# A change to a kernel

A Trainium2 kernel in Tile for eight cores. Each change is traced through the code before it is run; then its result is given, and at the end why.

## The inputs

From the reference program:

~~~python
kernel_name = 'mk_prb_d1_jaxref_r8_ec6bf3'
_drawn_inputs = setup_float32
def setup_float32(seed: int=0):
    np.random.seed(seed)
    _w = jnp.asarray
    def _L0_attn_setup():
        import jax, jax.numpy as jnp
        import numpy as np
        import math
        EMB = 128
        HEADS = 16
        B, S = (2, 256)
        key = jax.random.key(0)
        k_x, k_wq, k_bq, k_wu, k_bu = jax.random.split(key, 5)
        lim = 1.0 / math.sqrt(EMB)
        x = jax.random.normal(k_x, (B, S, EMB), dtype=jnp.float32)
        wq = jax.random.uniform(k_wq, (EMB, EMB), jnp.float32, -lim, lim)
        bq = jax.random.uniform(k_bq, (EMB,), jnp.float32, -lim, lim)
        wu = jax.random.uniform(k_wu, (EMB, EMB), jnp.float32, -lim, lim)
        bu = jax.random.uniform(k_bu, (EMB,), jnp.float32, -lim, lim)
        return {'x': x, 'wq': wq, 'bq': bq, 'wu': wu, 'bu': bu}
    _L0_attn_in = _L0_attn_setup()
    def _L0_ffn_setup():
        import jax, jax.numpy as jnp
        import numpy as np
        D_IN, D_HID = (128, 512)
        def _ternary(key, shape):
            return jax.random.randint(key, shape, -1, 2).astype(jnp.float32)
        def _tlin(x, w, s):
            return jnp.einsum('bsi,oi->bso', x, w) * s
        key = jax.random.key(0)
        ks = jax.random.split(key, 12)
        inv = lambda fan: 1.0 / np.sqrt(fan).astype(np.float32)
        return {'x': jax.random.normal(ks[0], (4, 256, D_IN), dtype=jnp.float32), 'w1_w': _ternary(ks[1], (D_HID, D_IN)), 'w1_s': jax.random.uniform(ks[2], (D_HID,), dtype=jnp.float32) * inv(D_IN), 'w2_w': _ternary(ks[3], (D_HID, D_IN)), 'w2_s': jax.random.uniform(ks[4], (D_HID,), dtype=jnp.float32) * inv(D_IN), 'h1_w': _ternary(ks[5], (D_HID, D_HID)), 'h1_s': jax.random.uniform(ks[6], (D_HID,), dtype=jnp.float32) * inv(D_HID), 'h2_w': _ternary(ks[7], (D_HID, D_HID)), 'h2_s': jax.random.uniform(ks[8], (D_HID,), dtype=jnp.float32) * inv(D_HID), 'w3_w': _ternary(ks[9], (D_IN, D_HID)), 'w3_s': jax.random.uniform(ks[10], (D_IN,), dtype=jnp.float32) * inv(D_HID)}
    _L0_ffn_in = _L0_ffn_setup()
    _d = {'L0_attn_x': _L0_attn_in['x'], 'L0_attn_wq': _L0_attn_in['wq'], 'L0_attn_bq': _L0_attn_in['bq'], 'L0_attn_wu': _L0_attn_in['wu'], 'L0_attn_bu': _L0_attn_in['bu'], 'L0_ffn_w1_w': _L0_ffn_in['w1_w'], 'L0_ffn_w1_s': _L0_ffn_in['w1_s'], 'L0_ffn_w2_w': _L0_ffn_in['w2_w'], 'L0_ffn_w2_s': _L0_ffn_in['w2_s'], 'L0_ffn_h1_w': _L0_ffn_in['h1_w'], 'L0_ffn_h1_s': _L0_ffn_in['h1_s'], 'L0_ffn_h2_w': _L0_ffn_in['h2_w'], 'L0_ffn_h2_s': _L0_ffn_in['h2_s'], 'L0_ffn_w3_w': _L0_ffn_in['w3_w'], 'L0_ffn_w3_s': _L0_ffn_in['w3_s']}
    _x0 = _d['L0_attn_x']
    _d['L0_attn_x'] = jax.random.normal(jax.random.fold_in(jax.random.key(0), 1), (32, 256, 128), dtype=_x0.dtype)
    del _x0
    return _d
def setup_float32(seed=0):
    import zlib
    import numpy as np
    out = dict(_drawn_inputs(seed))
    spreads = {}
    factors = {}
    for name, (base, spread) in spreads.items():
        noise = np.random.default_rng([zlib.crc32(name.encode()), seed]).standard_normal(out[name].shape)
        drawn = base * np.exp(spread * noise) if base else spread * noise
        out[name] = jnp.asarray(drawn.astype(out[name].dtype))
    for name, factor in factors.items():
        out[name] = (out[name] * factor).astype(out[name].dtype)
    return out
def setup_inputs():
    return {k: jnp.asarray(v).astype(jnp.bfloat16) for k, v in setup_float32(0).items()}
~~~

## The kernel

This version passes the check below.

~~~python
from contextlib import ExitStack
from concourse import mybir
from concourse.masks import make_identity
F32 = mybir.dt.float32
BF = mybir.dt.bfloat16
AF = mybir.ActivationFunctionType
OP = mybir.AluOpType
AX = mybir.AxisListType
ET = mybir.EngineType
def input_shard_spec():
    return {"L0_attn_x": (("core_a", "core_b", "hbm"), None, None)}
def kernel(tc, ins, outs):
    with ExitStack() as st:
        _body(tc, ins, outs, st)
def _body(tc, ins, outs, st):
    nc = tc.nc
    out = outs[0]
    x_d = ins["L0_attn_x"]
    sb = st.enter_context(tc.sbuf_pool(name="sb", bufs=1))
    pp = st.enter_context(tc.sbuf_pool(name="pp", bufs=3))
    psS = st.enter_context(tc.psum_pool(name="psS", bufs=3))
    psM = st.enter_context(tc.psum_pool(name="psM", bufs=1))
    st.enter_context(tc.manual_schedule(engines={ET.PE, ET.Activation, ET.DVE, ET.SP}))
    def sbt(name, shape, dt=BF):
        return sb.tile(shape, dt, name=name)
    def big():
        return psS.tile([128, 2, 512], F32, name="S")
    M0 = psM.tile([128, 512], F32, name="M0")
    M1 = psM.tile([128, 512], F32, name="M1")
    slots = [M0[:, 0:256], M0[:, 256:512], M1[:, 256:512]]
    sidx = [0]
    def slot():
        sidx[0] += 1
        return slots[sidx[0] % 3]
    xs = sbt("xs", [128, 4, 2, 128])
    xv = x_d.rearrange("b (p a) e -> p b a e", a=2)
    nc.sync.dma_start(out=xs[:, 0:2], in_=xv[:, 0:2])
    nc.scalar.dma_start(out=xs[:, 2:4], in_=xv[:, 2:4])
    sv = sbt("sv", [128, 4, 4])
    for i, k in enumerate(["w1_s", "w2_s", "h1_s", "h2_s"]):
        nc.scalar.dma_start(out=sv[:, i, :], in_=ins["L0_ffn_" + k].rearrange("(p c) -> p c", c=4))
    zz = sbt("zz", [128, 512])
    nc.vector.memset(zz[:], 0.0)
    bq4 = sbt("bq4", [128, 16])
    nc.vector.memset(bq4[:], 0.0)
    eps = sbt("eps", [128, 1], F32)
    nc.vector.memset(eps[:], 1e-5)
    wqz = sbt("wqz", [128, 16, 32])
    nc.vector.memset(wqz[:], 0.0)
    w1n = sbt("w1n", [128, 4, 128])
    nc.sync.dma_start(out=w1n[:], in_=ins["L0_ffn_w1_w"].rearrange("(p c) i -> p c i", c=4))
    wqn = sbt("wqn", [128, 128])
    nc.sync.dma_start(out=wqn[:], in_=ins["L0_attn_wq"][:, :])
    w2n = sbt("w2n", [128, 4, 128])
    nc.sync.dma_start(out=w2n[:], in_=ins["L0_ffn_w2_w"].rearrange("(p c) i -> p c i", c=4))
    bqT = ins["L0_attn_bq"].rearrange("(j d) -> d j", d=8)
    for r in range(4):
        nc.sync.dma_start(out=bq4[32 * r:32 * r + 8, :], in_=bqT)
    h1n = sbt("h1n", [128, 4, 512])
    nc.sync.dma_start(out=h1n[:], in_=ins["L0_ffn_h1_w"].rearrange("(p c) i -> p c i", c=4))
    wun = sbt("wun", [128, 128])
    nc.sync.dma_start(out=wun[:], in_=ins["L0_attn_wu"][:, :])
    h2n = sbt("h2n", [128, 4, 512])
    nc.sync.dma_start(out=h2n[:], in_=ins["L0_ffn_h2_w"].rearrange("(p c) i -> p c i", c=4))
    w3n = sbt("w3n", [128, 512])
    nc.sync.dma_start(out=w3n[:], in_=ins["L0_ffn_w3_w"][:, :])
    ident = sbt("ident", [128, 128])
    make_identity(nc, ident[:])
    I32 = sbt("I32", [128, 4, 8])
    nc.gpsimd.tensor_copy(I32[:], ident[:].rearrange("p (x q) -> p x q", x=4)[:, :, 0:8])
    sf = sbt("sf", [128, 4, 4], F32)
    nc.gpsimd.tensor_copy(sf[:], sv[:])
    ws = [sbt("w1s", [128, 4, 128]), sbt("w2s", [128, 4, 128]), sbt("h1s", [128, 4, 512]), sbt("h2s", [128, 4, 512])]
    def wscale(i, src):
        for c in range(4):
            nc.gpsimd.tensor_scalar(out=ws[i][:, c, :], in0=src[:, c, :], scalar1=sf[:, i, c:c + 1], scalar2=None, op0=OP.mult)
    wscale(0, w1n)
    wscale(1, w2n)
    Vsb = sbt("Vsb", [128, 16, 2, 4, 9])
    nc.gpsimd.memset(Vsb[:, :, :, :, 8:9], 1.0)
    wscale(2, h1n)
    s3b = sbt("s3b", [128, 128])
    nc.gpsimd.dma_start(out=s3b[:], in_=ins["L0_ffn_w3_s"].rearrange("(o e) -> o e", o=1).to_broadcast([128, 128]))
    bub = sbt("bub", [128, 128])
    nc.gpsimd.dma_start(out=bub[:], in_=ins["L0_attn_bu"].rearrange("(o e) -> o e", o=1).to_broadcast([128, 128]))
    wscale(3, h2n)
    wur = sbt("wur", [128, 4, 4, 4, 8])
    wv = wun[:].rearrange("e (h b j d) -> e h j b d", h=2, b=4, j=2)
    for h in range(2):
        for jj in range(2):
            nc.gpsimd.tensor_copy(wur[:, 2 * h + jj], wv[:, h, jj].rearrange("e b (o d) -> e b o d", o=1).to_broadcast([128, 4, 4, 8]))
    resid = sbt("resid", [128, 8, 128], F32)
    nc.gpsimd.tensor_tensor(out=resid[:], in0=xs[:].rearrange("p b a e -> p (b a) e"),
                            in1=bub[:].rearrange("p (o e) -> p o e", o=1).to_broadcast([128, 8, 128]), op=OP.add)
    wt = big()
    def warm(n):
        for _ in range(n):
            nc.tensor.matmul(wt[:, 0, :], lhsT=zz[:, 0:128], rhs=zz[:], start=True, stop=True, skip_group_check=True)
    st6 = sbt("st6", [128, 8, 6], F32)
    mv = sbt("mv", [128, 8, 2], F32)
    sd = sbt("sd", [128, 8], F32)
    rstd = sbt("rstd", [128, 8], F32)
    nb = sbt("nb", [128, 8], F32)
    xn = sbt("xn", [128, 8, 128])
    xT = sbt("xT", [128, 1024])
    w12T = sbt("w12T", [128, 8, 128])
    def stats(i):
        nc.vector.bn_stats(out=st6[:, i, :], in_=xs[:, i // 2, i % 2, :])
    def aggr(hf):
        for i in range(4 * hf, 4 * hf + 4):
            nc.vector.bn_aggr(out=mv[:, i, :], in_=st6[:, i, :])
    def rs(hf):
        s4 = slice(4 * hf, 4 * hf + 4)
        nc.vector.reciprocal(out=rstd[:, s4], in_=sd[:, s4])
        nc.vector.scalar_tensor_tensor(out=nb[:, s4], in0=mv[:, s4, 0], scalar=-1.0, in1=rstd[:, s4], op0=OP.mult, op1=OP.mult)
    def sq(hf):
        s4 = slice(4 * hf, 4 * hf + 4)
        nc.scalar.activation(out=sd[:, s4], in_=mv[:, s4, 1], func=AF.Sqrt, bias=eps[:, 0:1])
    def nrm_v(i):
        nc.vector.tensor_scalar(out=xn[:, i, :], in0=xs[:, i // 2, i % 2, :], scalar1=mv[:, i, 0:1],
                                scalar2=rstd[:, i:i + 1], op0=OP.subtract, op1=OP.mult)
    def nrm_a(i):
        nc.scalar.activation(out=xn[:, i, :], in_=xs[:, i // 2, i % 2, :], func=AF.Identity, scale=rstd[:, i:i + 1], bias=nb[:, i:i + 1])
    def tr_mm(tv, srcs):
        for q, sr in enumerate(srcs):
            nc.tensor.transpose(tv[:, q * 128:q * 128 + 128], sr, ident[:])
    def bf(ap):
        return ap.bitcast(BF)
    xb = bf(M1[:])
    wb = bf(M0[:])
    warm(6)
    tr_mm(wb[:, 0:512], [ws[0][:, c, :] for c in range(4)])
    tr_mm(xb[:, 0:128], [wqn[:]])
    warm(2)
    tr_mm(wb[:, 512:1024], [ws[1][:, c, :] for c in range(4)])
    for i in range(4):
        stats(i)
    aggr(0)
    sq(0)
    stats(4)
    stats(5)
    nc.scalar.copy(wqz[:, :, 0:8], xb[:, 0:128].rearrange("p (j d) -> p j d", d=8))
    rs(0)
    nrm_v(0)
    nrm_v(1)
    nc.scalar.copy(w12T[:, 0:4].rearrange("p c o -> p (c o)"), wb[:, 0:512])
    nrm_a(2)
    nrm_a(3)
    stats(6)
    stats(7)
    aggr(1)
    sq(1)
    tr_mm(xb[:, 256:768], [xn[:, i, :] for i in range(4)])
    rs(1)
    nc.vector.tensor_copy(xT[:, 0:512], xb[:, 256:768])
    nrm_v(4)
    nrm_v(5)
    nrm_a(6)
    nrm_a(7)
    KX = sbt("KX", [128, 16, 16, 16])
    sil = sbt("sil", [128, 4, 1024])
    hT = sbt("hT", [128, 4, 1024])
    def q_piece(jq):
        ps = big()
        pv = ps[:].rearrange("k t (j y q) -> k (t j) y q", j=2, y=16)
        for jj in range(4):
            for r in range(4):
                nc.tensor.matmul(pv[32 * r:32 * r + 32, jj].rearrange("k y (a q) -> k y a q", a=2), lhsT=wqz[:, 4 * jq + jj, :],
                                 rhs=xT[:, 256 * r:256 * r + 256].rearrange("k (a y q) -> k y a q", a=2, y=16),
                                 start=True, stop=True, skip_group_check=True)
        nc.vector.tensor_tensor(out=KX[:, :, 4 * jq:4 * jq + 4].rearrange("k y j q -> k j y q"), in0=pv,
                                in1=bq4[:, 4 * jq:4 * jq + 4].rearrange("k (j o q) -> k j o q", o=1, q=1).to_broadcast([128, 4, 16, 16]), op=OP.add)
    ab = [M0, M1]
    def a_piece(u):
        hf, c = u // 4, u % 4
        ps = ab[u % 2]
        cs = slice(512 * hf, 512 * hf + 512)
        nc.tensor.matmul(ps[:], lhsT=w12T[:, c, :], rhs=xT[:, cs], start=True, stop=True, skip_group_check=True)
        nc.scalar.activation(out=sil[:, c, cs], in_=ps[:], func=AF.Silu)
    def b_piece(c, k):
        cs = slice(256 * k, 256 * k + 256)
        ps = slot()
        nc.tensor.matmul(ps, lhsT=w12T[:, 4 + c, :], rhs=xT[:, cs], start=True, stop=True, skip_group_check=True)
        nc.vector.tensor_tensor(out=hT[:, c, cs], in0=ps, in1=sil[:, c, cs], op=OP.mult)
    def v_piece(y4):
        ps = slot()
        for y in range(4):
            for h in range(2):
                o = (2 * y + h) * 32
                nc.tensor.matmul(ps[:, o:o + 32], lhsT=KX[:, y4 + y, 8 * h:8 * h + 8].rearrange("k j q -> k (j q)"),
                                 rhs=I32[:].rearrange("p x i -> p (x i)"), start=True, stop=True, skip_group_check=True)
        nc.vector.tensor_copy(Vsb[:, y4:y4 + 4, :, :, 0:8].rearrange("p y h x i -> p (y h x) i"),
                              ps.rearrange("p (k i) -> p k i", i=8))
    SC = 1.0 / (128.0 ** 0.5)
    On = sbt("On", [128, 16, 2, 4, 8])
    OT = sbt("OT", [128, 2, 4, 16, 8])
    rec = sbt("rec", [128, 16, 8], F32)
    pre = sbt("pre", [128, 4, 1024])
    g1 = sbt("g1", [128, 4, 1024])
    g2 = sbt("g2", [128, 4, 1024])
    Ps = {}
    def fill(y):
        Ss = [big(), big()]
        for h in range(2):
            for r in range(4):
                nc.tensor.matmul(Ss[r // 2][:, r % 2, 256 * h:256 * h + 256],
                                 lhsT=KX[32 * r:32 * r + 32, y, 8 * h:8 * h + 8].rearrange("k j q -> k (j q)"),
                                 rhs=KX[32 * r:32 * r + 32, y].rearrange("k j q -> k (j q)"), start=True, stop=True, skip_group_check=True)
        P = pp.tile([128, 4, 2, 256], BF, name="P")
        Ps[y] = (P, Ss)
    def expo(y, rp):
        P, Ss = Ps[y]
        nc.scalar.activation(out=P[:, 2 * rp:2 * rp + 2].rearrange("p r h q -> p (r h q)"), in_=Ss[rp][:].rearrange("p r q -> p (r q)"),
                             func=AF.Exp, scale=SC)
    def av(y, rp):
        P, _ = Ps[y]
        pov = M1[:, 0:216].rearrange("p (y h x i) -> p y h x i", y=3, h=2, x=4)
        for r in (2 * rp, 2 * rp + 1):
            for hq in range(2):
                for h in range(2):
                    nc.tensor.matmul(pov[:, y % 3, hq, r, :], lhsT=P[:, r, h, 128 * hq:128 * hq + 128], rhs=Vsb[:, y, h, r, :],
                                     start=h == 0, stop=h == 1, skip_group_check=True)
    def norm(y0, n):
        pk = M1[:, 0:72 * n].rearrange("p (k i) -> p k i", i=9)
        rk = rec[:, y0:y0 + n].rearrange("p y k -> p (y k)")
        nc.vector.reciprocal(out=rk, in_=pk[:, :, 8])
        nc.vector.tensor_tensor(out=On[:, y0:y0 + n].rearrange("p y h x d -> p (y h x) d"), in0=pk[:, :, 0:8],
                                in1=rk.rearrange("p (k o) -> p k o", o=1).to_broadcast([128, 8 * n, 8]), op=OP.mult)
        for hq in range(2):
            nc.vector.transpose(out=OT[:, hq, :, y0:y0 + n].rearrange("p k y q -> p y k q"),
                                in_=On[:, y0:y0 + n, hq].rearrange("p y x d -> p y (x d)"))
    def h1_piece(k, co):
        cs = slice(256 * k, 256 * k + 256)
        ps = slot()
        for ci in range(4):
            nc.tensor.matmul(ps, lhsT=h1T[:, 4 * co + ci, :], rhs=hT[:, ci, cs], start=ci == 0, stop=ci == 3, skip_group_check=True)
        nc.vector.tensor_copy(pre[:, co, cs], ps)
    h1T = sbt("h1T", [128, 16, 128])
    h2T = sbt("h2T", [128, 16, 128])
    w3T = sbt("w3T", [128, 4, 128])
    WUZ = sbt("WUZ", [128, 4, 4, 128])
    mx = sbt("mx", [128, 4], F32)
    def hw_tr(dst, src, co):
        tv = bf(slot())
        tr_mm(tv, [src[:, co, :].rearrange("p (q c) -> p c q", c=4)[:, ci, :] for ci in range(4)])
        nc.vector.tensor_copy(dst[:, 4 * co:4 * co + 4].rearrange("p c o -> p (c o)"), tv)
    def w3_tr():
        tv = bf(slot())
        tr_mm(tv, [w3n[:].rearrange("p (q c) -> p c q", c=4)[:, ci, :] for ci in range(4)])
        nc.vector.tensor_tensor(out=w3T[:], in0=tv.rearrange("p (c o) -> p c o", c=4),
                                in1=s3b[:].rearrange("p (c o) -> p c o", c=1).to_broadcast([128, 4, 128]), op=OP.mult)
    def wu_tr(k2):
        if k2 == 0:
            nc.vector.tensor_reduce(out=mx[:], in_=ident[:].rearrange("p (b x d) -> p x b d", b=4, x=4), axis=AX.XY, op=OP.add)
        ps = slot()
        for k in range(2):
            nc.tensor.matmul(ps[:, k * 128:k * 128 + 128], lhsT=wur[:, 2 * k2 + k].rearrange("e b x d -> e (b x d)"), rhs=ident[:],
                             start=True, stop=True, skip_group_check=True)
        for xq in range(4):
            nc.vector.tensor_scalar(out=WUZ[:, 2 * k2:2 * k2 + 2, xq, :], in0=ps.rearrange("p (k e) -> p k e", k=2), scalar1=mx[:, xq:xq + 1],
                                    scalar2=None, op0=OP.mult)
    a_piece_0 = M0
    tr_mm(xb[:, 0:512], [xn[:, i, :] for i in range(4, 8)])
    nc.scalar.copy(w12T[:, 4:8].rearrange("p c o -> p (c o)"), wb[:, 512:1024])
    nc.vector.tensor_copy(xT[:, 512:1024], xb[:, 0:512])
    a_piece(0)
    q_piece(0)
    a_piece(1)
    q_piece(1)
    a_piece(2)
    q_piece(2)
    a_piece(3)
    a_piece(4)
    q_piece(3)
    a_piece(5)
    a_piece(6)
    a_piece(7)
    v_piece(0)
    fill(0)
    for k in range(4):
        hw_tr(h1T, ws[2], k)
    for c in range(4):
        b_piece(c, 0)
    v_piece(4)
    L = lambda f, *a: (lambda: f(*a))
    jobs = {y: [] for y in range(16)}
    for n in range(16):
        jobs[min(n, 15)].append(L(h1_piece, n // 4, n % 4))
        if n < 12:
            jobs[n].append(L(b_piece, n % 4, 1 + n // 4))
    jobs[4].append(L(v_piece, 8))
    jobs[7].append(L(v_piece, 12))
    for k in range(4):
        jobs[6 + 2 * k].append(L(hw_tr, h2T, ws[3], k))
    jobs[13].append(w3_tr)
    jobs[14].append(L(wu_tr, 0))
    jobs[15].append(L(wu_tr, 1))
    for y in range(16):
        expo(y, 0)
        expo(y, 1)
        if y + 1 < 16:
            fill(y + 1)
        av(y, 0)
        js = jobs.get(y, [])
        half = (len(js) + 1) // 2
        for j in js[:half]:
            j()
        av(y, 1)
        for j in js[half:]:
            j()
        if y % 3 == 2 or y == 15:
            norm(y - y % 3, y % 3 + 1)
    Yt = big()
    yb = sbt("yb", [128, 4, 2, 128])
    evs = [sbt("ev%d" % k, [128, 8, 256]) for k in range(4)]
    with tc.collective(replica_groups=[list(range(8))], shared_outs=[e[:] for e in evs], sems=4) as cc:
        for k in range(4):
            cs = slice(256 * k, 256 * k + 256)
            nc.scalar.activation(out=g1[:, :, cs], in_=pre[:, :, cs], func=AF.Gelu)
        for a in range(2):
            for k in range(4):
                nc.tensor.matmul(Yt[:, a, :], lhsT=OT[:, k // 2, 2 * (k % 2) + a].rearrange("p y q -> p (y q)"),
                                 rhs=WUZ[:, k].rearrange("p x e -> p (x e)"), start=k == 0, stop=False, skip_group_check=True)
        Hs = {}
        def h2_mm(k):
            cs = slice(256 * k, 256 * k + 256)
            H = Hs[k] = big()
            for co in range(4):
                for ci in range(4):
                    nc.tensor.matmul(H[:, co // 2, 256 * (co % 2):256 * (co % 2) + 256], lhsT=h2T[:, 4 * co + ci, :], rhs=g1[:, ci, cs],
                                     start=ci == 0, stop=ci == 3, skip_group_check=True)
            nc.scalar.activation(out=g2[:, :, cs], in_=H[:].rearrange("p t (c q) -> p (t c) q", c=2), func=AF.Gelu)
        def fin(k):
            for a in range(2):
                for ci in range(4):
                    nc.tensor.matmul(Yt[:, a, 128 * k:128 * k + 128], lhsT=g2[:, ci, 256 * k + 128 * a:256 * k + 128 * a + 128],
                                     rhs=w3T[:, ci, :], start=False, stop=ci == 3, skip_group_check=True)
            nc.vector.tensor_tensor(out=yb[:, k], in0=Yt[:, :, 128 * k:128 * k + 128], in1=resid[:, 2 * k:2 * k + 2], op=OP.add)
            cc.remote_dma_broadcast_einops(evs[k][:], yb[:, k].rearrange("p a e -> p (a e)"), remote_sem=cc.sems[k], repeat="R p f -> S p R f")
        h2_mm(0)
        h2_mm(1)
        fin(0)
        h2_mm(2)
        fin(1)
        h2_mm(3)
        fin(2)
        fin(3)
        for k in range(4):
            cc.wait_inc(cc.sems[k], 16, acquire=[evs[k][:]])
    ov = out.rearrange("(R b) (p a) e -> p R b (a e)", R=8, a=2)
    for k in range(4):
        nc.sync.dma_start(out=ov[:, :, k, :], in_=evs[k][:])
~~~

## The check

Each version is built for the chip and then run in the instruction-level simulator with its race detector on. The run must end, and the outputs must be finite and agree with the reference within bounds. A version can fail by a data race, a semaphore race, a deadlock, NaN or inf, wrong values, a read of memory that it has not written, or a refusal by the build. The simulator fills memory that was never written with NaN and refuses most reads of bytes that still belong to an earlier tile. Tile gives a tile its slot at its first write; tiles of one tag take their slots in the order in which the code first writes them, while other ready work may be reordered; a deadlock over slots is found when the kernel is built.

## Change 1, to the kernel above

~~~diff
--- before.py
+++ after.py
@@ -19,19 +19,20 @@
     sb = st.enter_context(tc.sbuf_pool(name="sb", bufs=1))
     pp = st.enter_context(tc.sbuf_pool(name="pp", bufs=3))
     psS = st.enter_context(tc.psum_pool(name="psS", bufs=3))
-    psM = st.enter_context(tc.psum_pool(name="psM", bufs=1))
-    st.enter_context(tc.manual_schedule(engines={ET.PE, ET.Activation, ET.DVE, ET.SP}))
+    psM = st.enter_context(tc.psum_pool(name="psM", bufs=2))
+    st.enter_context(tc.manual_schedule(engines={ET.PE, ET.Activation, ET.DVE, ET.SP, ET.Pool}))
     def sbt(name, shape, dt=BF):
         return sb.tile(shape, dt, name=name)
     def big():
         return psS.tile([128, 2, 512], F32, name="S")
-    M0 = psM.tile([128, 512], F32, name="M0")
-    M1 = psM.tile([128, 512], F32, name="M1")
-    slots = [M0[:, 0:256], M0[:, 256:512], M1[:, 256:512]]
-    sidx = [0]
-    def slot():
-        sidx[0] += 1
-        return slots[sidx[0] % 3]
+    def bank():
+        return psM.tile([128, 512], F32, name="M")
+    cur = [None]
+    def slot(first=False):
+        if first:
+            cur[0] = bank()
+            return cur[0][:, 0:256]
+        return cur[0][:, 256:512]
     xs = sbt("xs", [128, 4, 2, 128])
     xv = x_d.rearrange("b (p a) e -> p b a e", a=2)
     nc.sync.dma_start(out=xs[:, 0:2], in_=xv[:, 0:2])
@@ -68,22 +69,17 @@
     make_identity(nc, ident[:])
     I32 = sbt("I32", [128, 4, 8])
     nc.gpsimd.tensor_copy(I32[:], ident[:].rearrange("p (x q) -> p x q", x=4)[:, :, 0:8])
-    sf = sbt("sf", [128, 4, 4], F32)
-    nc.gpsimd.tensor_copy(sf[:], sv[:])
-    ws = [sbt("w1s", [128, 4, 128]), sbt("w2s", [128, 4, 128]), sbt("h1s", [128, 4, 512]), sbt("h2s", [128, 4, 512])]
-    def wscale(i, src):
-        for c in range(4):
-            nc.gpsimd.tensor_scalar(out=ws[i][:, c, :], in0=src[:, c, :], scalar1=sf[:, i, c:c + 1], scalar2=None, op0=OP.mult)
-    wscale(0, w1n)
-    wscale(1, w2n)
     Vsb = sbt("Vsb", [128, 16, 2, 4, 9])
     nc.gpsimd.memset(Vsb[:, :, :, :, 8:9], 1.0)
-    wscale(2, h1n)
     s3b = sbt("s3b", [128, 128])
     nc.gpsimd.dma_start(out=s3b[:], in_=ins["L0_ffn_w3_s"].rearrange("(o e) -> o e", o=1).to_broadcast([128, 128]))
     bub = sbt("bub", [128, 128])
     nc.gpsimd.dma_start(out=bub[:], in_=ins["L0_attn_bu"].rearrange("(o e) -> o e", o=1).to_broadcast([128, 128]))
-    wscale(3, h2n)
+    sf = sbt("sf", [128, 4, 4], F32)
+    nc.gpsimd.tensor_copy(sf[:], sv[:])
+    h2s = sbt("h2s", [128, 4, 512])
+    for c in range(4):
+        nc.gpsimd.tensor_scalar(out=h2s[:, c, :], in0=h2n[:, c, :], scalar1=sf[:, 3, c:c + 1], scalar2=None, op0=OP.mult)
     wur = sbt("wur", [128, 4, 4, 4, 8])
     wv = wun[:].rearrange("e (h b j d) -> e h j b d", h=2, b=4, j=2)
     for h in range(2):
@@ -126,13 +122,14 @@
             nc.tensor.transpose(tv[:, q * 128:q * 128 + 128], sr, ident[:])
     def bf(ap):
         return ap.bitcast(BF)
-    xb = bf(M1[:])
-    wb = bf(M0[:])
+    xb = bf(wt[:, 1, :])
+    wb = bf(bank()[:])
+    xc = bf(bank()[:])
     warm(6)
-    tr_mm(wb[:, 0:512], [ws[0][:, c, :] for c in range(4)])
+    tr_mm(wb[:, 0:512], [w1n[:, c, :] for c in range(4)])
     tr_mm(xb[:, 0:128], [wqn[:]])
     warm(2)
-    tr_mm(wb[:, 512:1024], [ws[1][:, c, :] for c in range(4)])
+    tr_mm(wb[:, 512:1024], [w2n[:, c, :] for c in range(4)])
     for i in range(4):
         stats(i)
     aggr(0)
@@ -150,9 +147,9 @@
     stats(7)
     aggr(1)
     sq(1)
-    tr_mm(xb[:, 256:768], [xn[:, i, :] for i in range(4)])
+    tr_mm(xc[:, 0:512], [xn[:, i, :] for i in range(4)])
     rs(1)
-    nc.vector.tensor_copy(xT[:, 0:512], xb[:, 256:768])
+    nc.vector.tensor_copy(xT[:, 0:512], xc[:, 0:512])
     nrm_v(4)
     nrm_v(5)
     nrm_a(6)
@@ -160,30 +157,31 @@
     KX = sbt("KX", [128, 16, 16, 16])
     sil = sbt("sil", [128, 4, 1024])
     hT = sbt("hT", [128, 4, 1024])
-    def q_piece(jq):
-        ps = big()
-        pv = ps[:].rearrange("k t (j y q) -> k (t j) y q", j=2, y=16)
-        for jj in range(4):
+    def q_mm(pv, ph, j0, n):
+        for jj in range(n):
             for r in range(4):
-                nc.tensor.matmul(pv[32 * r:32 * r + 32, jj].rearrange("k y (a q) -> k y a q", a=2), lhsT=wqz[:, 4 * jq + jj, :],
-                                 rhs=xT[:, 256 * r:256 * r + 256].rearrange("k (a y q) -> k y a q", a=2, y=16),
+                nc.tensor.matmul(pv[32 * r:32 * r + 32, jj].rearrange("k y (a q) -> k y a q", a=2), lhsT=wqz[:, j0 + jj, :],
+                                 rhs=xT[:, 256 * r:256 * r + 256].rearrange("k (a y q) -> k y a q", a=2, y=16)[:, 8 * ph:8 * ph + 8],
                                  start=True, stop=True, skip_group_check=True)
-        nc.vector.tensor_tensor(out=KX[:, :, 4 * jq:4 * jq + 4].rearrange("k y j q -> k j y q"), in0=pv,
-                                in1=bq4[:, 4 * jq:4 * jq + 4].rearrange("k (j o q) -> k j o q", o=1, q=1).to_broadcast([128, 4, 16, 16]), op=OP.add)
-    ab = [M0, M1]
+        nc.vector.tensor_tensor(out=KX[:, 8 * ph:8 * ph + 8, j0:j0 + n].rearrange("k y j q -> k j y q"), in0=pv,
+                                in1=bq4[:, j0:j0 + n].rearrange("k (j o q) -> k j o q", o=1, q=1).to_broadcast([128, n, 8, 16]), op=OP.add)
+    def q_piece(jh):
+        q_mm(big()[:].rearrange("k t (j y q) -> k (t j) y q", j=4, y=8), 0, 8 * jh, 8)
+    def q_late(jq, first=False):
+        q_mm(bank()[:].rearrange("k (j y q) -> k j y q", j=4, y=8), 1, 4 * jq, 4)
     def a_piece(u):
         hf, c = u // 4, u % 4
-        ps = ab[u % 2]
+        ps = bank()
         cs = slice(512 * hf, 512 * hf + 512)
         nc.tensor.matmul(ps[:], lhsT=w12T[:, c, :], rhs=xT[:, cs], start=True, stop=True, skip_group_check=True)
-        nc.scalar.activation(out=sil[:, c, cs], in_=ps[:], func=AF.Silu)
-    def b_piece(c, k):
+        nc.scalar.activation(out=sil[:, c, cs], in_=ps[:], func=AF.Silu, scale=sf[:, 0, c:c + 1])
+    def b_piece(c, k, first=False):
         cs = slice(256 * k, 256 * k + 256)
-        ps = slot()
+        ps = slot(first)
         nc.tensor.matmul(ps, lhsT=w12T[:, 4 + c, :], rhs=xT[:, cs], start=True, stop=True, skip_group_check=True)
-        nc.vector.tensor_tensor(out=hT[:, c, cs], in0=ps, in1=sil[:, c, cs], op=OP.mult)
-    def v_piece(y4):
-        ps = slot()
+        nc.vector.scalar_tensor_tensor(out=hT[:, c, cs], in0=ps, scalar=sf[:, 1, c:c + 1], in1=sil[:, c, cs], op0=OP.mult, op1=OP.mult)
+    def v_piece(y4, first=False):
+        ps = slot(first)
         for y in range(4):
             for h in range(2):
                 o = (2 * y + h) * 32
@@ -212,16 +210,19 @@
         P, Ss = Ps[y]
         nc.scalar.activation(out=P[:, 2 * rp:2 * rp + 2].rearrange("p r h q -> p (r h q)"), in_=Ss[rp][:].rearrange("p r q -> p (r q)"),
                              func=AF.Exp, scale=SC)
-    def av(y, rp):
+    Oe = sbt("Oe", [128, 16, 72], F32)
+    def av(y):
         P, _ = Ps[y]
-        pov = M1[:, 0:216].rearrange("p (y h x i) -> p y h x i", y=3, h=2, x=4)
-        for r in (2 * rp, 2 * rp + 1):
+        cur[0] = bank()
+        pov = cur[0][:, 0:72].rearrange("p (h x i) -> p h x i", h=2, x=4)
+        for r in range(4):
             for hq in range(2):
                 for h in range(2):
-                    nc.tensor.matmul(pov[:, y % 3, hq, r, :], lhsT=P[:, r, h, 128 * hq:128 * hq + 128], rhs=Vsb[:, y, h, r, :],
+                    nc.tensor.matmul(pov[:, hq, r, :], lhsT=P[:, r, h, 128 * hq:128 * hq + 128], rhs=Vsb[:, y, h, r, :],
                                      start=h == 0, stop=h == 1, skip_group_check=True)
+        nc.vector.tensor_copy(Oe[:, y, :], cur[0][:, 0:72])
     def norm(y0, n):
-        pk = M1[:, 0:72 * n].rearrange("p (k i) -> p k i", i=9)
+        pk = Oe[:, y0:y0 + n].rearrange("p y (k i) -> p (y k) i", i=9)
         rk = rec[:, y0:y0 + n].rearrange("p y k -> p (y k)")
         nc.vector.reciprocal(out=rk, in_=pk[:, :, 8])
         nc.vector.tensor_tensor(out=On[:, y0:y0 + n].rearrange("p y h x d -> p (y h x) d"), in0=pk[:, :, 0:8],
@@ -229,87 +230,94 @@
         for hq in range(2):
             nc.vector.transpose(out=OT[:, hq, :, y0:y0 + n].rearrange("p k y q -> p y k q"),
                                 in_=On[:, y0:y0 + n, hq].rearrange("p y x d -> p y (x d)"))
-    def h1_piece(k, co):
+    def h1_piece(k, co, first=False):
         cs = slice(256 * k, 256 * k + 256)
-        ps = slot()
+        ps = slot(first)
         for ci in range(4):
             nc.tensor.matmul(ps, lhsT=h1T[:, 4 * co + ci, :], rhs=hT[:, ci, cs], start=ci == 0, stop=ci == 3, skip_group_check=True)
-        nc.vector.tensor_copy(pre[:, co, cs], ps)
+        nc.vector.tensor_scalar(out=pre[:, co, cs], in0=ps, scalar1=sf[:, 2, co:co + 1], scalar2=None, op0=OP.mult)
     h1T = sbt("h1T", [128, 16, 128])
     h2T = sbt("h2T", [128, 16, 128])
     w3T = sbt("w3T", [128, 4, 128])
     WUZ = sbt("WUZ", [128, 4, 4, 128])
     mx = sbt("mx", [128, 4], F32)
-    def hw_tr(dst, src, co):
-        tv = bf(slot())
+    def hw_tr(dst, src, co, first=False):
+        tv = bf(slot(first))
         tr_mm(tv, [src[:, co, :].rearrange("p (q c) -> p c q", c=4)[:, ci, :] for ci in range(4)])
         nc.vector.tensor_copy(dst[:, 4 * co:4 * co + 4].rearrange("p c o -> p (c o)"), tv)
-    def w3_tr():
-        tv = bf(slot())
+    def w3_tr(first=False):
+        tv = bf(slot(first))
         tr_mm(tv, [w3n[:].rearrange("p (q c) -> p c q", c=4)[:, ci, :] for ci in range(4)])
         nc.vector.tensor_tensor(out=w3T[:], in0=tv.rearrange("p (c o) -> p c o", c=4),
                                 in1=s3b[:].rearrange("p (c o) -> p c o", c=1).to_broadcast([128, 4, 128]), op=OP.mult)
-    def wu_tr(k2):
+    def wu_tr(k2, first=False):
         if k2 == 0:
             nc.vector.tensor_reduce(out=mx[:], in_=ident[:].rearrange("p (b x d) -> p x b d", b=4, x=4), axis=AX.XY, op=OP.add)
-        ps = slot()
+        ps = slot(first)
         for k in range(2):
             nc.tensor.matmul(ps[:, k * 128:k * 128 + 128], lhsT=wur[:, 2 * k2 + k].rearrange("e b x d -> e (b x d)"), rhs=ident[:],
                              start=True, stop=True, skip_group_check=True)
         for xq in range(4):
             nc.vector.tensor_scalar(out=WUZ[:, 2 * k2:2 * k2 + 2, xq, :], in0=ps.rearrange("p (k e) -> p k e", k=2), scalar1=mx[:, xq:xq + 1],
                                     scalar2=None, op0=OP.mult)
-    a_piece_0 = M0
-    tr_mm(xb[:, 0:512], [xn[:, i, :] for i in range(4, 8)])
+    xd = bf(bank()[:])
+    tr_mm(xd[:, 0:512], [xn[:, i, :] for i in range(4, 8)])
     nc.scalar.copy(w12T[:, 4:8].rearrange("p c o -> p (c o)"), wb[:, 512:1024])
-    nc.vector.tensor_copy(xT[:, 512:1024], xb[:, 0:512])
+    nc.vector.tensor_copy(xT[:, 512:1024], xd[:, 0:512])
     a_piece(0)
+    a_piece(1)
     q_piece(0)
-    a_piece(1)
+    a_piece(2)
     q_piece(1)
-    a_piece(2)
-    q_piece(2)
     a_piece(3)
     a_piece(4)
-    q_piece(3)
     a_piece(5)
+    fill(0)
     a_piece(6)
     a_piece(7)
-    v_piece(0)
-    fill(0)
+    v_piece(0, True)
+    hw_tr(h1T, h1n, 0)
+    hw_tr(h1T, h1n, 1, True)
+    hw_tr(h1T, h1n, 2)
+    hw_tr(h1T, h1n, 3, True)
+    b_piece(0, 0)
+    b_piece(1, 0, True)
+    b_piece(2, 0)
+    b_piece(3, 0, True)
+    v_piece(4)
+    L = lambda f, *a: (lambda first: f(*a, first))
+    jobs = {y: [] for y in range(17)}
+    for n in range(12):
+        jobs[n].append(L(b_piece, n % 4, 1 + n // 4))
+    jobs[12].append(w3_tr)
+    jobs[13].append(L(wu_tr, 0))
+    jobs[14].append(L(wu_tr, 1))
+    for n in range(16):
+        jobs[n].append(L(h1_piece, n // 4, n % 4))
+    jobs[3].append(L(v_piece, 8))
+    jobs[6].append(L(v_piece, 12))
     for k in range(4):
-        hw_tr(h1T, ws[2], k)
-    for c in range(4):
-        b_piece(c, 0)
-    v_piece(4)
-    L = lambda f, *a: (lambda: f(*a))
-    jobs = {y: [] for y in range(16)}
-    for n in range(16):
-        jobs[min(n, 15)].append(L(h1_piece, n // 4, n % 4))
-        if n < 12:
-            jobs[n].append(L(b_piece, n % 4, 1 + n // 4))
-    jobs[4].append(L(v_piece, 8))
-    jobs[7].append(L(v_piece, 12))
-    for k in range(4):
-        jobs[6 + 2 * k].append(L(hw_tr, h2T, ws[3], k))
-    jobs[13].append(w3_tr)
-    jobs[14].append(L(wu_tr, 0))
-    jobs[15].append(L(wu_tr, 1))
+        jobs[7 + 2 * k].append(L(hw_tr, h2T, h2s, k))
+    def run_jobs(js):
+        for i, j in enumerate(js):
+            j(i % 2 == 1)
     for y in range(16):
         expo(y, 0)
         expo(y, 1)
         if y + 1 < 16:
             fill(y + 1)
-        av(y, 0)
-        js = jobs.get(y, [])
-        half = (len(js) + 1) // 2
-        for j in js[:half]:
-            j()
-        av(y, 1)
-        for j in js[half:]:
-            j()
-        if y % 3 == 2 or y == 15:
-            norm(y - y % 3, y % 3 + 1)
+        js = jobs[y]
+        if y == 0:
+            cur[0] = bank()
+        else:
+            av(y - 1)
+        if y and y % 4 == 0:
+            norm(y - 4, 4)
+        run_jobs(js)
+        if 1 <= y <= 4:
+            q_late(y - 1)
+    av(15)
+    norm(12, 4)
     Yt = big()
     yb = sbt("yb", [128, 4, 2, 128])
     evs = [sbt("ev%d" % k, [128, 8, 256]) for k in range(4)]
~~~

### Trace

1. The hunks, in order.
- `psM` goes to `bufs=2`; Pool joins `manual_schedule`; `M0`/`M1` give way to `bank()`, tag "M"; `slot(first)` hands out halves of `cur[0]`.
- `wscale` is removed except for `h2s`; `sf` moves later on Pool.
- `xb` becomes bank 1 of `wt`; `wb`, `xc` are "M" tiles; raw `w1n`, `w2n` are transposed.
- The first `xn` transposes go to `xc`.
- `q_mm` splits `KX` by y half; `a_piece`, `b_piece` apply `sf`; `v_piece` takes `first`.
- `av(y)` takes a fresh bank and copies to `Oe`; `norm` reads `Oe`.
- `h1_piece` scales by `sf`; `xd` is a third "M" tile; prologue order and job table change; `q_late` enters the loop.

2. PSUM space. "S" is 3 slots × 2 banks = 6; "M" is 2 slots × 1 bank = 2. Total 8 of 8 banks, as before. SBUF drops `w1s`, `w2s`, `h1s` (6 KiB per partition) and gains `Oe` (16×72×4 = 4608 B), a net fall.

3. "M" slots in the prologue. Can a first write wait on a reader stuck behind it?
- `wb` takes one slot at `tr_mm(wb[:, 0:512], ...)`, `xc` the other at `tr_mm(xc[:, 0:512], ...)`.
- `xd` needs a free slot. `xc` is freed by `tensor_copy(xT[:, 0:512], xc[:, 0:512])`, which depends only on the `xc` transposes.
- `wb` is freed by `nc.scalar.copy(w12T[:, 4:8]..., wb[:, 512:1024])`. It is printed after the `xd` transposes but sits on ACT behind `nrm_a(7)` and reads only `wb`, so even if `xd` waited on it no cycle forms.
- `a_piece(0)` to `a_piece(7)` each free their bank through their own Silu.
The chain has no loop.

4. "S" slots. `wt` now lives until the `wqz` copy from `xb`, early on ACT. `q_piece(0)` and `q_piece(1)` take the other two slots. `fill(0)` needs two: the slot of `wt` and that of `q_piece(0)`, freed by its DVE add. `fill(1)` takes the slot of `q_piece(1)` and that of `Ss[0]`, freed by `expo(0, 0)`. The ACT queue ahead of `expo(0, 0)` holds Silu 6 and 7, whose matmuls precede `fill(1)` on PE. `P` has 3 slots; `P(y)` is freed by `av(y)` in trip y+1, before `expo(y+3, 0)` needs it.

5. PSUM accumulation. `warm(2)` writes `wt[:, 0, :]` with `start=True`, bank 0 only; `xb` is bank 1. In `av`, each pair `h=0,1` is issued back to back, so no later `start` falls inside an open group. `h1_piece` runs its four `ci` matmuls consecutively into one half bank. The Trainium skill, PSUM — Partial Sum Buffer, states that a starting matmul clears bits and leaves data, so the finished `av` result in columns 0:72 survives a job that starts in 256:512.

6. Scales. `sv` is loaded as `(p c) -> p c`, so `sf[p, i, c]` is the scale of row 4p+c. `w12T[:, c, :]` has columns p for row 4p+c, so the matmul output partition p is that row and `sf[:, 0, c:c + 1]` matches. The same holds for `sf[:, 1, c]` in `b_piece` and `sf[:, 2, co]` in `h1_piece`. Each is an fp32 SBUF pointer scalar with one PSUM tensor input, legal on ACT and DVE. `sf` is written once, by `tensor_copy(sf[:], sv[:])`, printed before every reader. On Pool it now queues behind two DMA issues that wait on nothing from other engines.

7. `q_mm` shapes. In `q_piece`, `pv` is [128, 8, 8, 16]: t·j = 2×4 = 8, 128 fp32 per `jj`. The rhs slice `[:, 8*ph:8*ph+8]` gives 8×2×8 = 128 columns. In `q_late`, 4×8×16 = 512 fills one bank. The writes to `KX[:, 8 * ph:8 * ph + 8, j0:j0 + n]` are:
- `q_piece(0)`: y 0..7, j 0..7
- `q_piece(1)`: y 0..7, j 8..15
- `q_late(jq)`: y 8..15, j 4jq..4jq+3, called at the end of trips y = 1, 2, 3, 4 with jq = 0, 1, 2, 3.

8. Readers of `KX` with y ≥ 8. `fill(8)` is issued in trip 7, after `q_late(3)` in trip 4. `v_piece(12)` is in `jobs[6]`, also after. `v_piece(8)` is in `jobs[3]`. Is `KX[:, 8:12]` complete by then?
- Trip 1: `run_jobs`, then `q_late(0)`, j 0..3.
- Trip 2: `run_jobs`, then `q_late(1)`, j 4..7.
- Trip 3: `run_jobs(jobs[3])` with `[b_piece(3, 1), h1_piece(0, 3), v_piece(8)]`, and only afterwards `q_late(2)`.
`v_piece(8)` reads `lhsT=KX[:, y4 + y, 8 * h:8 * h + 8]`. For y=0, h=0 that is `KX[:, 8, 0:8]`, written. For y=0, h=1 it is `KX[:, 8, 8:16]`, whose writers are `q_late(2)` and `q_late(3)`. Their matmuls come later in program order on PE, and their DVE adds depend on those matmuls. The Trainium skill, TensorE: Matmul & The Clock Gate, states that matmuls start and end in program order, so those adds cannot precede this read. `KX` has no memset and no other writer. The second matmul of `v_piece(8)` reads SBUF that nothing has written, and so do y = 9, 10, 11 with h=1. The bytes are 256 B per partition for each y. If the read is let through, NaN enters `Vsb[:, 8:12, 1]` and then `av(8)` to `av(11)`, `On`, `OT`, `Yt` and the output.

9. Loop slots up to that point. Trip 0: `cur[0] = bank()`, `b_piece(0, 1)` with `first` False writes 256:512; `h1_piece(0, 0)` with True takes a new bank. Trip 3: `av(2)` takes a bank shared with job 0, job 1 takes the second slot, `v_piece(8)` (i=2, False) uses its upper half. `q_late(2)` then waits for the `av(2)` bank, freed by the `Oe` copy and the `b_piece` multiply, both earlier on DVE. The longest lists hold three jobs, which fit these two banks; `jobs[15]` holds one.

10. Remaining data order. `h1_piece(1, 0)` at n=4 needs `hT[:, 0:4, 256:512]`, written at n = 0..3; `h1_piece(3, 0)` at n=12 needs k=3, written at n = 8..11. `av(y - 1)` reads `Vsb[:, 8]` in trip 9 and `Vsb[:, 12]` in trip 13, after trips 3 and 6. `norm(0, 4)` in trip 4 follows `av(3)`; `norm(12, 4)` follows `av(15)`. `h2T` is filled in trips 7, 9, 11, 13 from `h2s`; `WUZ` in trips 13 and 14. `w3_tr` in `jobs[12]` accepts `first` directly.

11. Weighing. Space fits, the slot chains traced have no cycle, and the moved scales match their partitions. One fault is certain on every schedule: in trip 3, `v_piece(8)` reads `KX[:, 8:12, 8:16]` before `q_late(2)` and `q_late(3)` write it. It should be met first as a read of unwritten SBUF; NaN in the output is the downstream form of the same fault, ranked second. The forecast is a failure by the unwritten read.

Verdict before the run: it reads memory that it has not written, or goes out of bounds (chance of passing: 2 in 100).

### Result

The version read memory that it had not written, or went out of bounds.

~~~text
concourse.bass_interp.WorkerFailure: Worker process crashed during simulation: 1 (exit code 1), 2 (exit code 1), 3 (exit code 1), 4 (exit code 1), 5 (exit code 1), 6 (exit code 1), 7 (exit code 1), 8 (exit code 1)
Worker 1 raised RuntimeError: Attempt to read data for sbuf tensor KX_234 (id: 36) accessed memory that's uninitialized
(The other workers' errors are in this exception's `raised`, and on stderr.)
~~~

## Trying a fix

Step 8 found this fault: the uninitialized `KX_234` is `KX`, whose y 8..11, j 8..15 block `v_piece(8)` in `jobs[3]` reads before `q_late(2)` and `q_late(3)` fill it. The call must follow trip 4 and precede `av(8)` in trip 9; `jobs[5]` does both.

~~~diff
--- before.py
+++ after.py
@@ -295,5 +295,5 @@
     for n in range(16):
         jobs[n].append(L(h1_piece, n // 4, n % 4))
-    jobs[3].append(L(v_piece, 8))
+    jobs[5].append(L(v_piece, 8))
     jobs[6].append(L(v_piece, 12))
     for k in range(4):
~~~

In trip 5 all four `q_late` calls are behind `v_piece(8)`, and `Vsb[:, 8:12]` is filled four trips before `av(8)`. `jobs[5]` grows to three entries, which still take two M banks, and no `q_late` bank follows them. PSUM and SBUF totals are unchanged. `v_piece(12)` in `jobs[6]` and `fill(8)` in trip 7 already come late enough. What remains is a fault in the later trips or the tail that the crash kept from showing; none is found in the code. Chance of passing: 91 in 100.

The patched version passed the check.

The run confirms, in the simulator only since the patched version was not run on a chip, that `jobs[5]` is late enough for `KX` and early enough for `av(8)`, and that no second fault was hidden. The patch cures the fault: the read now follows its writers. It gives up no part of the change; `v_piece(8)` only runs two trips later. The code shows no other place to mend.

## Why change 1 failed

The rule comes from the code's order: Tile makes a read wait only for writes that the code issues before it, so none of its own dependencies makes this read wait for a `q_late` that the code issues later. Before the change, `q_piece(0)` to `q_piece(3)` wrote all of `KX` before any `v_piece`, so this read found its data whichever trip `v_piece(8)` ran in. A chip would be harmed too (not run): the code shows stale SBUF flowing into `Vsb[:, 8:12, 1]` and on to the output.

The trace in hindsight. The forecast was right. Step 8 decided it, by listing trips 1 to 3 and finding `v_piece(8)` ahead of `q_late(2)` and `q_late(3)`. The result settles the ranking of step 11: the simulator refuses the unwritten read before any NaN reaches an output. The pass of the patched version also supports, in the simulator only, the slot, scale and data-order checks of steps 3 to 6, 9 and 10. The trace named no second fault, and none appeared.

To carry over. When the writes of a tile are split and part of them is deferred into a loop, list for every reader, in the job table or outside it, the trip in which it runs and the slice it reads, and compare with the trip, and the position inside the trip, of the last writer of that slice.
